# A change to a kernel

A Trainium2 kernel in raw Bass. Each change is traced through the code before it is run; then its result is given, and at the end why.

## The kernel

This version passes the check below. Parts that the changes do not touch are left out, as marked.

~~~python
from contextlib import ExitStack
import concourse.bass as bass
from concourse import mybir
ALU = mybir.AluOpType
ACT = mybir.ActivationFunctionType
AX = mybir.AxisListType
F32 = mybir.dt.float32
BF16 = mybir.dt.bfloat16
I32 = mybir.dt.int32
U8 = mybir.dt.uint8
P = 128
HEADS = 4
EPS = 1e-5
CLIP = 10.0
GRP = 4
GPI = 4
LEAD = 2 * GRP
TPI = GRP * GPI
NODE_BITS, NORMAL_BIT = 13, 27
LOW_BITS = 7
ANY_NODE = (1 << NODE_BITS) - 1
class Chain:
    def __init__(self, eng, sem):
        self.eng, self.sem, self.n = eng, sem, 0
    def __call__(self, ins):
        ins.then_inc(self.sem, 1)
        self.n += 1
    def wait(self, but=0):
        if self.n > but:
            self.eng.wait_ge(self.sem, self.n - but)
    def link(self, ins):
        self(ins)
        self.wait()
def gnn_kernel(nc, x, src, dst, qW, kW, vW, W_gcn, b_gcn, W_lin, b_lin, out):
    N, D = x.shape
    E = src.shape[0]
    DH = D // HEADS
    MSG = D + HEADS
    NB = -(-N // P)
    NS = NB + 1
    FULL = N // P
    REST = N - FULL * P
    NCOL = -(-E // (P * TPI)) * TPI
    LAST = E - (P - 1) * NCOL
    PAD_KEY = NB * P
    NT = -(-((E + NB * (P - 1)) // P) // TPI) * TPI
    NTP = NT + TPI
    GROUPS = NT // P + 1
    TAIL = NT - (GROUPS - 1) * P
    HT = NTP // 2
    ITERS = NT // TPI
    LANE = 1024
    HALF = LANE // 2
    IN_LANE = LANE.bit_length() - 1
    ALONE = 5
    ACROSS = P.bit_length() - 1
    TURNS = HALF // P
    NEVER = (1 << NORMAL_BIT) | (ANY_NODE << NODE_BITS)
    SIDE = 64
    FIRST_ROWS = 4
# ... lines 61 to 63 left out
    PER = NS // 5
    UNIT = PER // 2
    CHUNKS = [(b, b + PER) for b in range(0, NS, PER)]
    assert NS == 5 * PER and PER == 2 * UNIT
    BACK = P * NCOL // LANE
    ctx = ExitStack()
    with ctx:
        def sb(name, shape, dt=F32):
            return ctx.enter_context(nc.sbuf_tensor(name, shape, dt))
        def ps(name):
            return ctx.enter_context(nc.psum_tensor(name, [P, 512], F32))
        def sem(name):
            return ctx.enter_context(nc.semaphore(name))
        kv_table = nc.dram_tensor("kv_table", [NS * P, 2 * D], F32, kind="Internal").ap()
        g_table = nc.dram_tensor("g_table", [NS * P, D], F32, kind="Internal").ap()
        list0 = nc.dram_tensor("list0", [P * NCOL], I32, kind="Internal").ap()
        list1 = nc.dram_tensor("list1", [P * NCOL, 2], I32, kind="Internal").ap()
        X = sb("X", [P, NS, D])
        H = sb("H", [P, NS, D])
        Q = sb("Q", [P, NS, D])
        T1 = sb("T1", [P, NS, D])
        sums = sb("sums", [P, NS, MSG])
        G = sb("G", [P, NS, D])
# ... lines 87 to 120 left out
        ident = sb("ident", [P, P])
# ... lines 122 to 125 left out
        gl_w = sb("gl_w", [D, 2 * D])
        bias2 = sb("bias2", [P, 2, D])
# ... lines 128 to 143 left out
        dinv = sb("dinv", [P, NS])
        stage = sb("stage", [P, 2, UNIT, D])
        hT = sb("hT", [D, 2, P])
# ... lines 147 to 161 left out
        psA = [ps("psA0"), ps("psA1")]
        psB = [ps("psB0"), ps("psB1")]
# ... lines 164 to 209 left out
        s_degroot = sem("degree_root")
        s_dinv = sem("degree_inverse_root")
        s_pstage = [sem("p_staged0"), sem("p_staged1")]
        s_pT = [sem("p_turned0"), sem("p_turned1")]
        s_phT = [sem("p_kept0"), sem("p_kept1")]
        s_pmm = [sem("p_product0"), sem("p_product1")]
        s_pq = [sem("p_first_out0"), sem("p_first_out1")]
        s_pkv = [sem("p_second_out0"), sem("p_second_out1")]
        s_tab = [[sem("table0_a"), sem("table0_b")], [sem("table1_a"), sem("table1_b")]]
        s_hots = sem("degree_hots")
        s_degmm = sem("degree_products")
        s_rows = sem("rows_loaded")
        s_rowf = sem("rows_float")
        s_rowT = sem("rows_turned")
# ... lines 224 to 238 left out
        s_msg = sem("messages_made")
        s_part = [sem("bucket_parts0"), sem("bucket_parts1")]
        s_y = sem("final_exp_in")
        s_ye = sem("final_exp_out")
        s_esq = sem("final_squares")
        s_den = sem("denominators")
        s_addend = sem("addends_made")
        s_fin = sem("result_made")
        s_out = sem("result_stored")
        s_pool = sem("pool_waited")
        def per_p(flat, n=NCOL):
            return flat.rearrange("(p c) -> p c", c=n)
        def wide(t, b0, b1):
            return t[:, b0:b1].rearrange("p (b a) -> p b a", a=1).to_broadcast([P, b1 - b0, D])
        block = ctx.enter_context(nc.Block())
        @block.sync
        def _(sp):
            sp.wait_ge(s_pads, 1)
            body = (P - 1) * NCOL
            sp.dma_start(src_i[0:P - 1, :], per_p(src[0:body])).then_inc(s_edges, 16)
            sp.dma_start(src_i[P - 1:P, 0:LAST], src[body:E].rearrange("(p c) -> p c", p=1)).then_inc(s_edges, 16)
            sp.dma_start(dst_i[0:P - 1, :], per_p(dst[0:body])).then_inc(s_edges, 16)
            sp.dma_start(dst_i[P - 1:P, 0:LAST], dst[body:E].rearrange("(p c) -> p c", p=1)).then_inc(s_edges, 16)
            sp.dma_start(nxt_i[0:P - 1, :], per_p(dst[1:body + 1])).then_inc(s_edges, 16)
            sp.dma_start(nxt_i[P - 1:P, 0:LAST - 1], dst[body + 1:E].rearrange("(p c) -> p c", p=1)).then_inc(s_edges, 16)
            sp.dma_start(X[:, 0:FULL, :], x[0:FULL * P, :].rearrange("(b p) d -> p b d", p=P)).then_inc(s_x, 16)
            sp.dma_start(X[0:REST, FULL, :], x[FULL * P:N, :]).then_inc(s_x, 16)
            def store_table(k, table):
                blocks = table.rearrange("(b p) w -> p b w", p=P)
                with sp.Fori(0, NS // PER) as i:
                    for u in range(2):
                        sp.wait_ge(s_pkv[k], i * PER + (u + 1) * UNIT)
                        at = i * PER + u * UNIT
                        sp.dma_start(blocks[:, bass.ds(at, UNIT), :],
                                     G[:, bass.ds(at, UNIT), :] if k else
                                     kv_stage[:, u * UNIT:(u + 1) * UNIT, :]).then_inc(s_tab[k][u], 16)
            store_table(0, kv_table)
            for h in range(2):
                sp.wait_ge(s_lane[1][h], ACROSS + 1)
                cut = slice(h * HALF, (h + 1) * HALF)
                sp.dma_start(list0.rearrange("(p c) -> p c", c=LANE)[:, cut],
                             keys[0][0:BACK, cut].bitcast(I32)).then_inc(s_list0, 16)
            store_table(1, g_table)
            for n, (b0, b1) in enumerate(CHUNKS):
                sp.wait_ge(s_fin, n + 1)
                full = min(b1, FULL)
                sp.dma_start(out[b0 * P:full * P, :].rearrange("(b p) d -> p b d", p=P), T1[:, b0:full, :]).then_inc(s_out, 16)
            sp.dma_start(out[FULL * P:N, :], T1[0:REST, FULL, :]).then_inc(s_out, 16)
            sp.wait_ge(s_out, 16 * (len(CHUNKS) + 1))
        @block.gpsimd
        def _(pool):
            nc.gpsimd.iota(iota_t, [[1, NTP]], base=0, channel_multiplier=0,
                           allow_small_or_imprecise_dtypes=True).then_inc(s_iota, 1)
            nc.gpsimd.iota(iota_n[:], [[1, P]], base=0, channel_multiplier=0,
                           allow_small_or_imprecise_dtypes=True).then_inc(s_iota, 1)
            nc.gpsimd.iota(diff[:], [[1, P]], base=0, channel_multiplier=-1,
                           allow_small_or_imprecise_dtypes=True).then_inc(s_iota, 1)
            nc.gpsimd.iota(tile_iota[:], [[P, GROUPS]], base=0, channel_multiplier=1,
                           allow_small_or_imprecise_dtypes=True).then_inc(s_iota, 1)
            nc.gpsimd.iota(lane_i[:], [[0, 1]], base=0, channel_multiplier=1).then_inc(s_iota, 1)
            def gather_list(k):
                pool.wait_ge(s_rowidx, 1)
                for g in range(GROUPS):
                    T = P if g < GROUPS - 1 else TAIL
                    nc.gpsimd.indirect_dma_start(
                        out=rows[0:T, g, :] if k else rows[0:T, g, 0:P], out_offset=None,
                        in_=list1.rearrange("(r l) k -> r (l k)", l=P) if k else list0.rearrange("(r l) -> r l", l=P),
                        in_offset=bass.IndirectOffsetOnAxis(ap=tile_row_i[0:T, k, g:g + 1], axis=0)
                    ).then_inc(s_rows if k else s_rows0[g // FIRST_ROWS], 16)
            def gather_list1():
                pool.wait_ge(s_list1, 16)
                gather_list(1)
            def gathers(k, table, width, free, after_first=None):
                def one(i, first):
                    for g in range(GPI):
                        pool.wait_ge(s_idx[k], i * GPI + (g + 1))
                        if not first:
                            pool.wait_ge(free, i * GPI + (g + 1 - GPI))
                        pool.sem_inc(s_pool, 1)
                        for j in range(GRP):
                            n = g * GRP + j
                            nc.gpsimd.indirect_dma_start(
                                out=got[:, n, 0:width], out_offset=None, in_=table,
                                in_offset=bass.IndirectOffsetOnAxis(ap=idx_ring[:, n:n + 1], axis=0)).then_inc(s_got[k][g], 16)
                one(0, True)
                if after_first:
# ... lines 325 to 327 left out
            def stage_tiles(k):
                def one(i, first):
                    for u in range(2):
                        if k:
                            pool.wait_ge(s_act[k], i + 1)
                            pool.sem_inc(s_pool, 1)
                        if not first:
                            pool.wait_ge(s_pT[k], i * PER + ((u + 1) * UNIT - PER))
                            pool.sem_inc(s_pool, 1)
                        nc.gpsimd.tensor_copy(stage[:, u, :, :].rearrange("p b d -> p (b d)"),
                                              H[:, bass.ds(i * PER + u * UNIT, UNIT), :].rearrange("p b d -> p (b d)")
                                              ).then_inc(s_pstage[k], 1)
# ... lines 340 to 344 left out
            def row_sums(total, values):
                n, at = D // 2, values
                while n > 3:
                    chain.link(nc.gpsimd.tensor_tensor(Q[:, :, 0:n], at[:, :, 0:n], at[:, :, n:2 * n], ALU.add))
                    n, at = n // 2, Q
                chain.link(nc.gpsimd.tensor_tensor(Q[:, :, 0:3], Q[:, :, 0:3], Q[:, :, 3:6], ALU.add))
                column = total[:].rearrange("p (b a) -> p b a", a=1)
                chain.link(nc.gpsimd.tensor_tensor(column, Q[:, :, 0:1], Q[:, :, 1:2], ALU.add))
                chain.link(nc.gpsimd.tensor_tensor(column, column, Q[:, :, 2:3], ALU.add))
# ... lines 354 to 358 left out
            row_sums(var, Q)
            nc.gpsimd.tensor_scalar(var[:], var[:], 1.0 / D, EPS, ALU.mult, ALU.add).then_inc(s_var[0], 1)
            pool.wait_ge(s_stat, 1)
            nc.gpsimd.tensor_tensor(H[:, :, :], H[:, :, :], wide(rstd, 0, NS), ALU.mult).then_inc(s_scaled, 1)
            pool.wait_ge(s_scaled, 1)
            nc.gpsimd.tensor_scalar(H[:, :, :], H[:, :, :], 0.0, None, ALU.max).then_inc(s_act[0], 1)
# ... lines 365 to 369 left out
            for h in range(2):
                pool.wait_ge(s_tab[0][h], 16 * (NS // PER))
            gathers(0, kv_table, 2 * D, s_msg, gather_list1)
            stage_tiles(1)
            for h in range(2):
                pool.wait_ge(s_tab[1][h], 16 * (NS // PER))
            gathers(1, g_table, D, s_part[1])
            for n, (b0, b1) in enumerate(CHUNKS):
# ... lines 378 to 383 left out
        def _(act):
# ... lines 385 to 388 left out
            for n, w in enumerate((W_gcn, W_lin)):
                act.dma_start(gl_w[:, n * D:(n + 1) * D], w).then_inc(s_w, 16)
            for n, b in enumerate((b_gcn, b_lin)):
                act.dma_start(bias2[:, n, :], b.rearrange("(a d) -> a d", a=1).to_broadcast([P, D])).then_inc(s_w, 16)
            def root_of(k, n):
                cut = bass.ds(n * PER, PER) if k else slice(0, NS)
                act.wait_ge(s_var[k], n + 1)
                nc.scalar.activation(rstd[:, cut], var[:, cut], ACT.Sqrt).then_inc(s_root[k], 1)
            def count_above(k, key_i, buckets):
                for b in buckets:
                    a.wait(1)
                    a(nc.scalar.activation(sign_out[:, a.n % 2, :], key_i[:], ACT.Sign, bias=bounds[:, b:b + 1],
                                           accum_out=over[:, k, b:b + 1]))
            def sort_turns(k, between):
                for s in range(ACROSS):
                    for h in range(2):
                        cut = slice(h * HALF, (h + 1) * HALF)
                        act.wait_ge(s_lane[k][h], s + 1)
                        nc.scalar.activation(plain[:, cut], keys[0][:, cut], ACT.Copy,
# ... lines 408 to 414 left out
            def projection(k):
                def keep_turned(b, j, first):
                    act.wait_ge(s_pT[k], b + 1)
                    if not (first and j < 2):
                        act.wait_ge(s_pmm[k], b - 1)
                    nc.scalar.copy(hT[:, j % 2, :], psA[j % 2][0:D, 0:P]).then_inc(s_phT[k], 1)
                def products(b, j, i, first):
                    bank = psB[j % 2]
                    act.wait_ge(s_pmm[k], b + 1)
                    nc.scalar.copy(Q[:, bass.ds(b, 1), :].rearrange("p a d -> p (a d)"),
                                   bank[:, D:2 * D] if k else bank[:, 0:D]).then_inc(s_pq[k], 1)
                    if k == 0:
                        if j % UNIT == 0 and not first:
                            act.wait_ge(s_tab[k][j // UNIT], i * 16)
                        nc.scalar.copy(kv_stage[:, j, :], bank[:, D:3 * D]).then_inc(s_pkv[k], 1)
                    else:
                        nc.scalar.activation(G[:, bass.ds(b, 1), :].rearrange("p a d -> p (a d)"), bank[:, 0:D], ACT.Copy,
                                             scale=dinv[:, bass.ds(b, 1)]).then_inc(s_pkv[k], 1)
                def chunk(i, first=False, last=False):
                    keep_turned(i * PER, 0, first)
                    for j in range(PER):
                        if j + 1 < PER:
                            keep_turned(i * PER + (j + 1), j + 1, first)
                        products(i * PER + j, j, i, first)
                        if k and j == UNIT and not last:
                            root_of(1, i + 1)
                return chunk
            def feed(k, i, g):
                nc.scalar.copy(idx_ring[:, g * GRP:(g + 1) * GRP],
                               partner[:, bass.ds(i * TPI + g * GRP, GRP)]).then_inc(s_idx[k], 1)
            act.wait_ge(s_const, 1)
            act.wait_ge(s_edges, 16 * 6)
# ... lines 447 to 463 left out
            def between(s):
                if s < len(CHUNKS):
                    project_chunk(s, s == 0)
                    count_above(1, dst_i, range(early + s * (NB - early) // len(CHUNKS),
                                                early + (s + 1) * (NB - early) // len(CHUNKS)))
# ... lines 469 to 472 left out
            def attention(i, first):
                for g in range(GPI):
                    p = g % 2
                    G0 = i * GPI + g
                    act.wait_ge(s_got[0][g], i * 64 + 64)
                    feed(0, i + 1, g)
                    act.wait_ge(s_score, G0 + 1)
                    if not (first and g < 2):
                        act.wait_ge(s_part[0], G0 - 1)
                    nc.scalar.activation(msg[:, p, :, D:MSG],
                                         score[:, p, :].rearrange("p (t h) -> p t h", h=HEADS),
                                         ACT.Exp).then_inc(s_exp, 1)
                    act.wait_ge(s_hotp, G0 + 3)
                    act.wait_ge(s_q, G0 + 1)
                    nc.scalar.copy(hotT[:, p, :], turned_hot[p]).then_inc(s_hotT, 1)
                    widen((g + 2) % 4, G0 + 2, first and g < 2)
            def widen(place, G0, first):
                act.wait_ge(s_hot[0], G0 + 1)
                if not first:
                    act.wait_ge(s_part[0], G0 - (GPI - 1))
                nc.scalar.copy(hot[:, place, :, :], hot_b[:, place, :, :]).then_inc(s_wide, 1)
            for u in range(2):
                act.wait_ge(s_tab[0][u], 16 * (NS // PER))
            for n in range(2):
                act.wait_ge(s_hotp, n + 1)
                nc.scalar.copy(hotT[:, n, :], turned_hot[n]).then_inc(s_hotT, 1)
                widen(n, n, True)
            attention(0, True)
            with act.Fori(1, ITERS) as i:
                attention(i, False)
            act.wait_ge(s_degr, 1)
            nc.scalar.activation(root[:], deg[:], ACT.Sqrt).then_inc(s_degroot, 1)
            root_of(1, 0)
            act.wait_ge(s_dinv, 1)
            act.wait_ge(s_list1, 16)
            project_chunk = projection(1)
            project_chunk(0, first=True)
            with act.Fori(1, len(CHUNKS) - 1) as i:
                project_chunk(i)
            project_chunk(len(CHUNKS) - 1, last=True)
            act.wait_ge(s_rowk, GROUPS)
            for g in range(GPI):
                feed(1, 0, g)
            with act.Fori(0, ITERS) as i:
                for g in range(GPI):
                    act.wait_ge(s_got[1][g], i * 64 + 64)
                    feed(1, i + 1, g)
            for n, (b0, b1) in enumerate(CHUNKS):
                act.wait_ge(s_y, n + 1)
                nc.scalar.activation(H[:, b0:b1, :], G[:, b0:b1, :], ACT.Exp).then_inc(s_ye, 1)
                act.wait_ge(s_ye, n + 1)
                nc.scalar.activation(G[:, b0:b1, :], H[:, b0:b1, :], ACT.Square, bias=ones[:, 0:1]).then_inc(s_esq, 1)
                act.wait_ge(s_esq, n + 1)
                nc.scalar.activation(G[:, b0:b1, :], G[:, b0:b1, :], ACT.Identity, bias=ones[:, 0:1]).then_inc(s_den, 1)
        @block.tensor
        def _(pe):
            pe.wait_ge(s_const, 1)
# ... lines 530 to 544 left out
            pe.wait_ge(s_flagd, 1)
            nc.tensor.matmul(psD[:, 0:1], ones[:], flag[:, 0:1], start=True, stop=True).then_inc(s_flagp, 1)
            pe.wait_ge(s_flag, 1)
            unsorted = pe.value_load(flag_i[0:1, 0:1], min_val=0, max_val=1)
            with pe.If(unsorted > 0):
                sort_turns(0, lambda s: None)
            with pe.Else():
                pe.wait_ge(s_flag, 1)
            def projection(k, weights, width):
                def turn(b, j, i, first):
                    if j % UNIT == 0:
                        pe.wait_ge(s_pstage[k], i * 2 + (j // UNIT + 1))
                    if not (first and j < 2):
                        pe.wait_ge(s_phT[k], b - 1)
                    nc.tensor.transpose(psA[j % 2][0:D, 0:P], stage[:, j // UNIT, j % UNIT, :], ident[:]).then_inc(s_pT[k], 1)
                def chunk(i, first):
                    turn(i * PER, 0, i, first)
                    for j in range(PER):
                        b = i * PER + j
                        if j + 1 < PER:
                            turn(b + 1, j + 1, i, first)
                        pe.wait_ge(s_phT[k], b + 1)
                        if not (first and j < 2):
                            pe.wait_ge(s_pkv[k], b - 1)
                        nc.tensor.matmul(psB[j % 2][:, 0:width], hT[:, j % 2, :], weights[:, 0:width],
                                         start=True, stop=True).then_inc(s_pmm[k], 1)
                return chunk
            pe.wait_ge(s_w, 16 * 7)
            project_chunk = projection(0, qkv_w, 3 * D)
            def between(s):
                if s < len(CHUNKS):
                    project_chunk(s, s == 0)
                if s == len(CHUNKS) - 1:
                    pe.wait_ge(s_a, 2 * NB)
                    nc.tensor.matmul(psE[:, 0:2 * NB], ones[:], over[:, :, :].rearrange("p k b -> p (k b)"),
                                     start=True, stop=True).then_inc(s_above, 1)
                if s == len(CHUNKS):
                    pe.wait_ge(s_cols, 2)
                    nc.tensor.transpose(psE[:, P:2 * P], tile_end[:, :, :].rearrange("p k b -> p (k b)"), ident[:])
                    nc.tensor.transpose(psE[:, 2 * P:3 * P], shift[:, :, :].rearrange("p k b -> p (k b)"),
                                        ident[:]).then_inc(s_colT, 1)
                if s == len(CHUNKS) + 1:
                    pe.wait_ge(s_begun, 1)
# ... lines 588 to 598 left out
            for h in range(2):
                n_rows = FIRST_ROWS if h == 0 else GROUPS - FIRST_ROWS
                pe.wait_ge(s_rows0[h], 16 * n_rows)
                for n in range(n_rows):
                    g = h * FIRST_ROWS + n
                    T = P if g < GROUPS - 1 else TAIL
                    mm = nc.tensor.transpose(psA[h][:, n * P:n * P + T], rows[0:T, g, 0:P].bitcast(F32), ident[0:T, 0:T])
                mm.then_inc(s_turned0, 1)
            def turn_hot(g, G0):
                pe.wait_ge(s_hot[0], G0 + 1)
                for j in range(GRP):
                    mm = nc.tensor.transpose(turned_hot[g % 2][:, j * P:(j + 1) * P], hot_b[:, g, j, :], ident_b[:])
                mm.then_inc(s_hotp, 1)
            regs = [pe.alloc_register(f"tile_bucket{j}") for j in range(TPI)]
            def load_buckets(at, n):
                pe.load(regs[0:n], tile_b0[0:1, bass.ds(at, n)])
                return [pe.snap(r, min_val=0, max_val=NB) for r in regs[0:n]]
            def queries(p, buckets, G0):
                pe.wait_ge(s_hotT, G0 + 1)
                for j in range(GRP):
                    b = buckets[j]
                    mm = nc.tensor.matmul(psB[p][:, j * D:(j + 1) * D], hotT[:, p, j * P:(j + 1) * P],
                                          Q[:, bass.ds(b, 1), :].rearrange("p a d -> p (a d)"), start=True, stop=True)
                mm.then_inc(s_q, 1)
            def attention(i, first):
                buckets = load_buckets(i * TPI + (LEAD + GRP), TPI)
                for g in range(GPI):
                    p = g % 2
                    G0 = i * GPI + g
                    if not (first and g == 0):
                        pe.wait_ge(s_prod, G0)
                    queries(1 - p, buckets[g * GRP:(g + 1) * GRP], G0 + 1)
                    pe.wait_ge(s_hotT, G0 + 1)
                    turn_hot((g + 2) % 4, G0 + 2)
                    pe.wait_ge(s_hots, G0 + 1)
                    for j in range(GRP):
                        mm = nc.tensor.matmul(psD[:, 0:NS], low_hot[:, j, :], bkt_hot[:, j, :],
                                              start=False, stop=False, skip_group_check=True)
                    mm.then_inc(s_degmm, 1)
                    pe.wait_ge(s_msg, G0 + 1)
                    pe.wait_ge(s_wide, G0 + 1)
                    if not (first and g < 2):
                        pe.wait_ge(s_add[0], G0 * GRP + (1 - GRP))
                    for j in range(GRP):
                        mm = nc.tensor.matmul(psC[p][:, j * MSG:(j + 1) * MSG], hot[:, g, j, :], msg[:, p, j, :],
                                              start=True, stop=True)
                    mm.then_inc(s_part[0], 1)
            pe.wait_ge(s_tiled, 1)
            nc.tensor.matmul(psD[:, 0:NS], zero_b[:], zero_b[:, 0:NS], start=True, stop=False, skip_group_check=True)
            turn_hot(0, 0)
            turn_hot(1, 1)
            queries(0, load_buckets(LEAD, GRP), 0)
            attention(0, True)
            with pe.Fori(1, ITERS) as i:
                attention(i, False)
            project_chunk = projection(1, gl_w, 2 * D)
            project_chunk(0, True)
            with pe.Fori(1, len(CHUNKS)) as i:
                project_chunk(i, False)
            for g in range(GROUPS):
                T = P if g < GROUPS - 1 else TAIL
                pe.wait_ge(s_rowf, g + 1)
                if g >= 2:
                    pe.wait_ge(s_rowk, g - 1)
                nc.tensor.transpose(psA[g % 2][:, 0:T], rows_f[0:T, 0:2 * P:2], ident[0:T, 0:T])
                nc.tensor.transpose(psA[g % 2][:, P:P + T], rows_f[0:T, 1:2 * P:2],
                                    ident[0:T, 0:T]).then_inc(s_rowT, 1)
            def convolve(i, first):
                for g in range(GPI):
                    p = g % 2
                    G0 = i * GPI + g
                    pe.wait_ge(s_hot[1], G0 + 1)
                    pe.wait_ge(s_got[1][g], i * 64 + 64)
                    if not (first and g < 2):
                        pe.wait_ge(s_add[1], G0 * GRP + (1 - GRP))
                    for j in range(GRP):
                        mm = nc.tensor.matmul(psC[p][:, j * D:(j + 1) * D], hot[:, g, j, :],
                                              got[:, g * GRP + j, 0:D], start=True, stop=True)
                    mm.then_inc(s_part[1], 1)
            convolve(0, True)
            with pe.Fori(1, ITERS) as i:
                convolve(i, False)
        @block.vector
        def _(dve):
            v = Chain(dve, s_v)
            for t in (src_i[:], dst_i[:], nxt_i):
                nc.vector.memset(t, PAD_KEY)
            nc.vector.memset(X[:, FULL:NS, :], 0.0)
# ... lines 687 to 699 left out
            v.link(nc.vector.memset(signs[:, ACROSS:ACROSS + 1], 1.0))
            nc.vector.tensor_scalar(bounds[:], iota_n[:, 0:NB], -float(P), 0.5 - P, ALU.mult, ALU.add).then_inc(s_const, 1)
            dve.wait_ge(s_const, 1)
            def pack(key, partner_of):
                ki = keys[0].bitcast(I32)
                nc.vector.memset(ki[:, NCOL:LANE], NEVER)
                v.link(nc.vector.tensor_scalar(ki[:, 0:NCOL], key[:], NODE_BITS, 1 << NORMAL_BIT,
                                               ALU.logical_shift_left, ALU.bitwise_or))
                v.link(nc.vector.tensor_tensor(ki[:, 0:NCOL], ki[:, 0:NCOL], partner_of[:], ALU.bitwise_or))
# ... lines 709 to 782 left out
            def shared_rows():
# ... lines 784 to 801 left out
                for k in range(2):
                    nc.vector.tensor_tensor_scan(tile_end[:, k, 0:NS], ones[:, 0:NS], n_tile[:, k, :], 0.0,
                                                 ALU.mult, ALU.add).then_inc(s_cols, 1)
            def buckets_begun():
                dve.wait_ge(s_colT, 1)
                v.link(nc.vector.tensor_copy(cols[:, 0:1], psE[:, P:P + 1]))
                v.link(nc.vector.tensor_copy(cols[:, 1:2], psE[:, 2 * P:2 * P + 1]))
                nc.vector.tensor_scalar(begun, iota_t, cols[:, 0:1], None, ALU.is_ge).then_inc(s_begun, 1)
            def mean_off(b0, b1):
                cut = slice(b0, b1)
                v.link(nc.vector.tensor_reduce(mean[:, cut], X[:, cut, :], AX.X, ALU.add))
                v.link(nc.vector.tensor_scalar(mean[:, cut], mean[:, cut], 1.0 / D, None, ALU.mult))
                return nc.vector.tensor_tensor(H[:, cut, :], X[:, cut, :], wide(mean, b0, b1), ALU.subtract)
            def variance(k, b0, b1):
                cut = slice(b0, b1)
                v.link(nc.vector.tensor_reduce(var[:, cut], T1[:, cut, :], AX.X, ALU.add))
                nc.vector.tensor_scalar(var[:, cut], var[:, cut], 1.0 / D, EPS, ALU.mult, ALU.add).then_inc(s_var[k], 1)
            def inverse_root(k, b0, b1, n=0):
                dve.wait_ge(s_root[k], n + 1)
                return nc.vector.reciprocal(rstd[:, b0:b1], rstd[:, b0:b1])
# ... lines 822 to 850 left out
            def between(s):
                if s < 0:
                    inverse_root(0, 0, NS).then_inc(s_stat, 1)
                if s == len(CHUNKS):
                    shared_rows()
                if s == len(CHUNKS) + 1:
                    buckets_begun()
# ... lines 858 to 891 left out
            def keep_rows(base):
                dve.wait_ge(s_rows, 16 * GROUPS)
                for g in range(GROUPS + 1):
                    T = P if g < GROUPS - 1 else TAIL
                    if g < GROUPS:
                        if g >= 1:
                            dve.wait_ge(s_rowT, g)
                        nc.vector.tensor_copy(rows_f[0:T, :], rows[0:T, g, :]).then_inc(s_rowf, 1)
                    if g >= 1:
                        T = P if g - 1 < GROUPS - 1 else TAIL
                        dve.wait_ge(s_rowT, g)
                        c = slice((g - 1) * P, (g - 1) * P + T)
                        nc.vector.tensor_tensor(key_l[:, c], psA[(g - 1) % 2][:, 0:T], base[:, c], ALU.subtract)
                        nc.vector.tensor_copy(partner[:, c], psA[(g - 1) % 2][:, P:P + T]).then_inc(s_rowk, 1)
                dve.wait_ge(s_rowk, GROUPS)
            def one_hots(k, g, i, off):
                for j in range(GRP):
                    ins = nc.vector.tensor_scalar((hot if k else hot_b)[:, g, j, :], (iota_n if k else iota_b)[:],
                                                  key_l[:, bass.ds(i * TPI + (off * GRP + j), 1)], None, ALU.is_equal)
                ins.then_inc(s_hot[k], 1)
            regs = [dve.alloc_register(f"tile_bucket{j}") for j in range(TPI)]
            def load_buckets(tile_b, at, n):
                dve.load(regs[0:n], tile_b[0:1, bass.ds(at, n)])
                return [dve.snap(r, min_val=0, max_val=NB) for r in regs[0:n]]
            def add_part(k, bucket, width, p, j, G0):
                at = sums[:, bass.ds(bucket, 1), 0:width].rearrange("p a d -> p (a d)")
                dve.wait_ge(s_add[k], G0 * GRP + (j + 1))
                nc.vector.tensor_tensor(at, at, psC[p][:, j * width:(j + 1) * width], ALU.add).then_inc(s_add[k], 1)
            def add_parts(k, buckets, width, p, G0):
                dve.wait_ge(s_part[k], G0 + 1)
                for j in range(GRP):
                    add_part(k, buckets[j], width, p, j, G0)
            def attention(i, first):
                buckets = load_buckets(tile_b0, i * TPI, TPI)
                for g in range(GPI):
                    p = g % 2
                    G0 = i * GPI + g
                    ahead = (g + 3) % 4
                    def one_hot(j):
                        return nc.vector.tensor_scalar(hot_b[:, ahead, j, :], iota_b[:],
                                                       key_l[:, bass.ds(i * TPI + ((g + 3) * GRP + j), 1)], None, ALU.is_equal)
                    def low_one_hot(j):
                        return nc.vector.tensor_scalar(low_hot[:, j, :], iota_b[:],
                                                       low_b[:, bass.ds(i * TPI + (g * GRP + j), 1)], None, ALU.is_equal)
                    def add(j):
                        if not (first and g < 2):
                            add_part(0, buckets[g * GRP + j], MSG, p, j, G0 - 2)
                    dve.wait_ge(s_q, G0 + 1)
                    dve.wait_ge(s_got[0][g], i * 64 + 64)
                    rows4 = got[:, g * GRP:(g + 1) * GRP, :]
                    nc.vector.tensor_tensor(prod, psB[p][:, 0:GRP * D].rearrange("p (t d) -> p t d", d=D),
                                            rows4[:, :, 0:D], ALU.mult).then_inc(s_prod, 1)
                    if not (first and g < 2):
                        dve.wait_ge(s_part[0], G0 - 1)
                    add(0)
                    if not (first and g == 0):
                        dve.wait_ge(s_degmm, G0)
                    columns = bkt_b[:, bass.ds(i * TPI + g * GRP, GRP)].rearrange("p (c a) -> p c a", a=1)
                    nc.vector.tensor_tensor(
                        bkt_hot[:], iota_b[:, 0:NS].rearrange("p (a n) -> p a n", a=1).to_broadcast([P, GRP, NS]),
                        columns.to_broadcast([P, GRP, NS]), ALU.is_equal)
                    add(1)
                    dve.wait_ge(s_prod, G0 + 1)
                    if not (first and g < 2):
                        dve.wait_ge(s_exp, G0 - 1)
                    nc.vector.tensor_reduce(score[:, p, :], prod.rearrange("p t (h d) -> p (t h) d", d=DH),
                                            AX.X, ALU.add).then_inc(s_red, 1)
                    add(2)
                    low_one_hot(0)
                    dve.wait_ge(s_red, G0 + 1)
                    nc.vector.tensor_scalar(score[:, p, :], score[:, p, :], -CLIP, CLIP, ALU.max, ALU.min
                                            ).then_inc(s_score, 1)
                    low_one_hot(1)
                    add(3)
                    low_one_hot(2)
                    low_one_hot(3).then_inc(s_hots, 1)
                    if not (first and g == 0):
                        dve.wait_ge(s_hotp, G0)
                        dve.wait_ge(s_wide, G0)
                    for j in range(GRP):
                        ins = one_hot(j)
                    ins.then_inc(s_hot[0], 1)
                    dve.wait_ge(s_exp, G0 + 1)
                    nc.vector.tensor_tensor(
                        msg[:, p, :, 0:D].rearrange("p t (h d) -> p t h d", h=HEADS),
                        rows4[:, :, D:2 * D].rearrange("p t (h d) -> p t h d", h=HEADS),
                        msg[:, p, :, D:MSG].rearrange("p t (h a) -> p t h a", a=1).to_broadcast([P, GRP, HEADS, DH]),
                        ALU.mult).then_inc(s_msg, 1)
            one_hots(0, 0, 0, 0)
            one_hots(0, 1, 0, 1)
# ... lines 982 to 996 left out
            dve.wait_ge(s_degroot, 1)
            nc.vector.reciprocal(dinv[:], root[:]).then_inc(s_dinv, 1)
            for n in range(len(CHUNKS) + 1):
                if n < len(CHUNKS):
                    b0, b1 = CHUNKS[n]
                    v.link(nc.vector.tensor_tensor(
                        T1[:, b0:b1, :].rearrange("p b (h d) -> p b h d", h=HEADS),
                        sums[:, b0:b1, 0:D].rearrange("p b (h d) -> p b h d", h=HEADS),
                        weights[:, b0:b1, :].rearrange("p b (h a) -> p b h a", a=1).to_broadcast([P, PER, HEADS, DH]),
                        ALU.mult))
                    v.link(nc.vector.tensor_tensor(X[:, b0:b1, :], X[:, b0:b1, :], T1[:, b0:b1, :], ALU.add))
                    v.link(mean_off(b0, b1))
                    v.link(nc.vector.tensor_tensor(T1[:, b0:b1, :], H[:, b0:b1, :], H[:, b0:b1, :], ALU.mult))
                    variance(1, b0, b1)
                if n >= 1:
                    b0, b1 = CHUNKS[n - 1]
                    v.link(inverse_root(1, b0, b1, n - 1))
                    nc.vector.scalar_tensor_tensor(out=H[:, b0:b1, :], in0=H[:, b0:b1, :], scalar=0.0,
                                                   in1=wide(rstd, b0, b1), op0=ALU.max, op1=ALU.mult).then_inc(s_act[1], 1)
            nc.vector.memset(sums[:, :, :], 0.0).then_inc(s_add[1], 1)
            keep_rows(base1)
            dve.wait_ge(s_w, 16 * 7)
            dve.wait_ge(s_pkv[1], NS)
            v.link(nc.vector.tensor_tensor(bias2[:, 0, :], bias2[:, 0, :], bias2[:, 1, :], ALU.add))
            def convolve(i, first, addend):
                buckets = load_buckets(tile_b1, i * TPI + (LEAD - GRP), TPI)
                for g in range(GPI):
                    p = g % 2
                    G0 = i * GPI + g
                    if not first:
                        dve.wait_ge(s_part[1], G0 - (GPI - 1))
                    one_hots(1, g, i, g)
                    if addend and g < 2:
                        at = Q[:, bass.ds(i, 1), :].rearrange("p a d -> p (a d)")
                        if g == 0:
                            nc.vector.scalar_tensor_tensor(
                                out=at, in0=G[:, bass.ds(i, 1), :].rearrange("p a d -> p (a d)"),
                                scalar=dinv[:, bass.ds(i, 1)], in1=at, op0=ALU.mult, op1=ALU.add).then_inc(s_addend, 1)
                        else:
                            dve.wait_ge(s_addend, i * 2 + 1)
                            nc.vector.tensor_tensor(at, at, bias2[:, 0, :], ALU.add).then_inc(s_addend, 1)
                    if not (first and g == 0):
                        add_parts(1, buckets[g * GRP:(g + 1) * GRP], D, 1 - p, G0 - 1)
            convolve(0, True, True)
            with dve.Fori(1, NS) as i:
                convolve(i, False, True)
            with dve.Fori(NS, ITERS) as i:
                convolve(i, False, False)
            add_parts(1, load_buckets(tile_b1, NT + (LEAD - GRP), GRP), D, last % 2, last)
            dve.wait_ge(s_add[1], NT + 1)
            dve.wait_ge(s_addend, 2 * NS)
            for n in range(len(CHUNKS) + 1):
                if n < len(CHUNKS):
                    b0, b1 = CHUNKS[n]
                    y = T1[:, b0:b1, :]
                    v.link(nc.vector.tensor_tensor(y, sums[:, b0:b1, 0:D], wide(dinv, b0, b1), ALU.mult))
                    v.link(nc.vector.tensor_tensor(y, y, Q[:, b0:b1, :], ALU.add))
                    nc.vector.tensor_scalar(G[:, b0:b1, :], y, 20.0, None, ALU.min).then_inc(s_y, 1)
# ... lines 1055 to 1060 left out
_INS = ["x", "src", "dst", "L0_gnn_qW", "L0_gnn_kW", "L0_gnn_vW", "L1_gnn_W_gcn", "L1_gnn_b_gcn",
        "L1_gnn_W_lin", "L1_gnn_b_lin"]
def kernel(**inputs):
# ... lines 1064 to 1069 left out
    for name in _INS:
        a = _np.ascontiguousarray(inputs[name])
        arrays[f"in_{name}"] = a
        args.append(nc.dram_tensor(f"in_{name}", a.shape, _mybir.dt.from_np(a.dtype), kind="ExternalInput").ap())
    args.append(nc.dram_tensor("out_x", inputs["x"].shape, _mybir.dt.float32, kind="ExternalOutput").ap())
# ... lines 1075 to 1078 left out
~~~

## The check

Each version is built for the chip and then run in the instruction-level simulator with its race detector on. The run must end, and the outputs must be finite and agree with the reference within bounds. A version can fail by a data race, a semaphore race, a deadlock, NaN or inf, wrong values, a read of memory that it has not written, or a refusal by the build. The simulator fills memory that was never written with NaN and refuses most reads of bytes that still belong to an earlier tile. The race detector takes semaphore waits and drains, with what follows from them, as order. Queue order serves between TensorE's matmuls and transposes, except in the row-tile case below; on another engine it does not order a compute instruction's write after an earlier compute instruction's read, whatever the distance. It also counts as data races, when nothing orders them, two engines on one PSUM bank and 32-partition quadrant, reads included; two matmuls from different row tiles of one tiling mode into one bank and quadrant; and two Pool instructions in which different Q7 cores both read or both write the same 16 partitions, the cores being counted from each operand's start partition. A wait on an engine's compute instruction covers its earlier compute instructions. Most reads of SBUF or PSUM bytes last written under another tensor's name are refused, padding included.

## Change 1, to the kernel above

~~~diff
--- before.py
+++ after.py
@@ -213,8 +213,14 @@
         s_pT = [sem("p_turned0"), sem("p_turned1")]
         s_phT = [sem("p_kept0"), sem("p_kept1")]
         s_pmm = [sem("p_product0"), sem("p_product1")]
-        s_pq = [sem("p_first_out0"), sem("p_first_out1")]
-        s_pkv = [sem("p_second_out0"), sem("p_second_out1")]
+        s_pq = sem("queries_kept")
+        s_pkv = [sem("table_rows_made0"), sem("table_rows_made1")]
+        s_sstage = sem("skip_staged")
+        s_sT = sem("skip_turned")
+        s_shT = sem("skip_turned_kept")
+        s_smm = sem("skip_product")
+        s_center = sem("means_subtracted")
+        s_square = sem("squares_made")
         s_tab = [[sem("table0_a"), sem("table0_b")], [sem("table1_a"), sem("table1_b")]]
         s_hots = sem("degree_hots")
         s_degmm = sem("degree_products")
@@ -242,6 +248,7 @@
         s_ye = sem("final_exp_out")
         s_esq = sem("final_squares")
         s_den = sem("denominators")
+        s_skip = sem("skip_and_self_loop")
         s_addend = sem("addends_made")
         s_fin = sem("result_made")
         s_out = sem("result_stored")
@@ -394,6 +401,11 @@
                 cut = bass.ds(n * PER, PER) if k else slice(0, NS)
                 act.wait_ge(s_var[k], n + 1)
                 nc.scalar.activation(rstd[:, cut], var[:, cut], ACT.Sqrt).then_inc(s_root[k], 1)
+            def square(n):
+                cut = bass.ds(n * PER, PER)
+                act.wait_ge(s_center, n + 1)
+                nc.scalar.activation(T1[:, cut, :].rearrange("p b d -> p (b d)"), H[:, cut, :].rearrange("p b d -> p (b d)"),
+                                     ACT.Square).then_inc(s_square, 1)
             def count_above(k, key_i, buckets):
                 for b in buckets:
                     a.wait(1)
@@ -421,9 +433,8 @@
                 def products(b, j, i, first):
                     bank = psB[j % 2]
                     act.wait_ge(s_pmm[k], b + 1)
-                    nc.scalar.copy(Q[:, bass.ds(b, 1), :].rearrange("p a d -> p (a d)"),
-                                   bank[:, D:2 * D] if k else bank[:, 0:D]).then_inc(s_pq[k], 1)
                     if k == 0:
+                        nc.scalar.copy(Q[:, bass.ds(b, 1), :].rearrange("p a d -> p (a d)"), bank[:, 0:D]).then_inc(s_pq, 1)
                         if j % UNIT == 0 and not first:
                             act.wait_ge(s_tab[k][j // UNIT], i * 16)
                         nc.scalar.copy(kv_stage[:, j, :], bank[:, D:3 * D]).then_inc(s_pkv[k], 1)
@@ -436,6 +447,8 @@
                         if j + 1 < PER:
                             keep_turned(i * PER + (j + 1), j + 1, first)
                         products(i * PER + j, j, i, first)
+                        if k and j == 1 and not last:
+                            square(i + 1)
                         if k and j == UNIT and not last:
                             root_of(1, i + 1)
                 return chunk
@@ -502,6 +515,7 @@
                 attention(i, False)
             act.wait_ge(s_degr, 1)
             nc.scalar.activation(root[:], deg[:], ACT.Sqrt).then_inc(s_degroot, 1)
+            square(0)
             root_of(1, 0)
             act.wait_ge(s_dinv, 1)
             act.wait_ge(s_list1, 16)
@@ -513,10 +527,25 @@
             act.wait_ge(s_rowk, GROUPS)
             for g in range(GPI):
                 feed(1, 0, g)
-            with act.Fori(0, ITERS) as i:
+            def feeds(i, skip, first=False):
                 for g in range(GPI):
                     act.wait_ge(s_got[1][g], i * 64 + 64)
                     feed(1, i + 1, g)
+                    if skip and g == 0:
+                        if not first:
+                            act.wait_ge(s_sT, i)
+                        nc.scalar.copy(stage[:, 0, 0, :], H[:, bass.ds(i, 1), :].rearrange("p a d -> p (a d)")
+                                       ).then_inc(s_sstage, 1)
+                    if skip and g == 2:
+                        act.wait_ge(s_sT, i + 1)
+                        if not first:
+                            act.wait_ge(s_smm, i)
+                        nc.scalar.copy(hT[:, 0, :], psA[0][0:D, 0:P]).then_inc(s_shT, 1)
+            feeds(0, True, True)
+            with act.Fori(1, NS) as i:
+                feeds(i, True)
+            with act.Fori(NS, ITERS) as i:
+                feeds(i, False)
             for n, (b0, b1) in enumerate(CHUNKS):
                 act.wait_ge(s_y, n + 1)
                 nc.scalar.activation(H[:, b0:b1, :], G[:, b0:b1, :], ACT.Exp).then_inc(s_ye, 1)
@@ -651,7 +680,7 @@
             attention(0, True)
             with pe.Fori(1, ITERS) as i:
                 attention(i, False)
-            project_chunk = projection(1, gl_w, 2 * D)
+            project_chunk = projection(1, gl_w, D)
             project_chunk(0, True)
             with pe.Fori(1, len(CHUNKS)) as i:
                 project_chunk(i, False)
@@ -663,7 +692,7 @@
                 nc.tensor.transpose(psA[g % 2][:, 0:T], rows_f[0:T, 0:2 * P:2], ident[0:T, 0:T])
                 nc.tensor.transpose(psA[g % 2][:, P:P + T], rows_f[0:T, 1:2 * P:2],
                                     ident[0:T, 0:T]).then_inc(s_rowT, 1)
-            def convolve(i, first):
+            def convolve(i, first, skip):
                 for g in range(GPI):
                     p = g % 2
                     G0 = i * GPI + g
@@ -675,9 +704,22 @@
                         mm = nc.tensor.matmul(psC[p][:, j * D:(j + 1) * D], hot[:, g, j, :],
                                               got[:, g * GRP + j, 0:D], start=True, stop=True)
                     mm.then_inc(s_part[1], 1)
-            convolve(0, True)
-            with pe.Fori(1, ITERS) as i:
-                convolve(i, False)
+                    if skip and g == 1:
+                        pe.wait_ge(s_sstage, i + 1)
+                        if not first:
+                            pe.wait_ge(s_shT, i)
+                        nc.tensor.transpose(psA[0][0:D, 0:P], stage[:, 0, 0, :], ident[:]).then_inc(s_sT, 1)
+                    if skip and g == 3:
+                        pe.wait_ge(s_shT, i + 1)
+                        if not first:
+                            pe.wait_ge(s_skip, i)
+                        nc.tensor.matmul(psB[0][:, 0:D], hT[:, 0, :], gl_w[:, D:2 * D], start=True, stop=True
+                                         ).then_inc(s_smm, 1)
+            convolve(0, True, True)
+            with pe.Fori(1, NS) as i:
+                convolve(i, False, True)
+            with pe.Fori(NS, ITERS) as i:
+                convolve(i, False, False)
         @block.vector
         def _(dve):
             v = Chain(dve, s_v)
@@ -1005,8 +1047,8 @@
                         weights[:, b0:b1, :].rearrange("p b (h a) -> p b h a", a=1).to_broadcast([P, PER, HEADS, DH]),
                         ALU.mult))
                     v.link(nc.vector.tensor_tensor(X[:, b0:b1, :], X[:, b0:b1, :], T1[:, b0:b1, :], ALU.add))
-                    v.link(mean_off(b0, b1))
-                    v.link(nc.vector.tensor_tensor(T1[:, b0:b1, :], H[:, b0:b1, :], H[:, b0:b1, :], ALU.mult))
+                    mean_off(b0, b1).then_inc(s_center, 1)
+                    dve.wait_ge(s_square, n + 1)
                     variance(1, b0, b1)
                 if n >= 1:
                     b0, b1 = CHUNKS[n - 1]
@@ -1018,6 +1060,16 @@
             dve.wait_ge(s_w, 16 * 7)
             dve.wait_ge(s_pkv[1], NS)
             v.link(nc.vector.tensor_tensor(bias2[:, 0, :], bias2[:, 0, :], bias2[:, 1, :], ALU.add))
+            def skip_branch(b, step):
+                at = Q[:, bass.ds(b, 1), :].rearrange("p a d -> p (a d)")
+                if step == 0:
+                    dve.wait_ge(s_smm, b + 1)
+                    nc.vector.scalar_tensor_tensor(
+                        out=at, in0=G[:, bass.ds(b, 1), :].rearrange("p a d -> p (a d)"), scalar=dinv[:, bass.ds(b, 1)],
+                        in1=psB[0][:, 0:D], op0=ALU.mult, op1=ALU.add).then_inc(s_skip, 1)
+                else:
+                    dve.wait_ge(s_skip, b + 1)
+                    nc.vector.tensor_tensor(at, at, bias2[:, 0, :], ALU.add).then_inc(s_addend, 1)
             def convolve(i, first, addend):
                 buckets = load_buckets(tile_b1, i * TPI + (LEAD - GRP), TPI)
                 for g in range(GPI):
@@ -1026,25 +1078,20 @@
                     if not first:
                         dve.wait_ge(s_part[1], G0 - (GPI - 1))
                     one_hots(1, g, i, g)
-                    if addend and g < 2:
-                        at = Q[:, bass.ds(i, 1), :].rearrange("p a d -> p (a d)")
-                        if g == 0:
-                            nc.vector.scalar_tensor_tensor(
-                                out=at, in0=G[:, bass.ds(i, 1), :].rearrange("p a d -> p (a d)"),
-                                scalar=dinv[:, bass.ds(i, 1)], in1=at, op0=ALU.mult, op1=ALU.add).then_inc(s_addend, 1)
-                        else:
-                            dve.wait_ge(s_addend, i * 2 + 1)
-                            nc.vector.tensor_tensor(at, at, bias2[:, 0, :], ALU.add).then_inc(s_addend, 1)
+                    if addend and g < 2 and not (first and g < 2):
+                        skip_branch(i - 1, g)
                     if not (first and g == 0):
                         add_parts(1, buckets[g * GRP:(g + 1) * GRP], D, 1 - p, G0 - 1)
             convolve(0, True, True)
             with dve.Fori(1, NS) as i:
                 convolve(i, False, True)
+            skip_branch(NS - 1, 0)
+            skip_branch(NS - 1, 1)
             with dve.Fori(NS, ITERS) as i:
                 convolve(i, False, False)
             add_parts(1, load_buckets(tile_b1, NT + (LEAD - GRP), GRP), D, last % 2, last)
             dve.wait_ge(s_add[1], NT + 1)
-            dve.wait_ge(s_addend, 2 * NS)
+            dve.wait_ge(s_addend, NS)
             for n in range(len(CHUNKS) + 1):
                 if n < len(CHUNKS):
                     b0, b1 = CHUNKS[n]
~~~

### Trace

1. The hunks in order.
- Semaphores: `s_pq` becomes single; `s_sstage`, `s_sT`, `s_shT`, `s_smm`, `s_center`, `s_square` are added.
- `s_skip` is added.
- `square(n)`: ScalarE reads `H[:, cut]`, writes `T1[:, cut]`, waits `s_center`, increments `s_square`.
- `products`: the `Q` copy stays only for `k == 0`.
- `square(i + 1)` goes in at `j == 1` of the second projection.
- `square(0)` goes in before `root_of(1, 0)`.
- `feeds`: ScalarE copies `H[:, i]` to `stage[:, 0, 0, :]` at g=0 and `psA[0]` to `hT[:, 0, :]` at g=2, for i below `NS`.
- TensorE: projection width goes from `2 * D` to `D`.
- TensorE `convolve`: a transpose into `psA[0]` at g=1 and a matmul into `psB[0]` with `gl_w[:, D:2 * D]` at g=3.
- VectorE: its squaring gives way to `s_center` and `s_square`.
- `skip_branch` writes `Q[:, b]` from `G`, `dinv`, `psB[0]`; the last addend wait becomes `NS`.

2. Sizes. `load_buckets` uses `max_val=NB`, `NS = 5 * PER`, `PER = 2 * UNIT`, so `NS` is a multiple of 10 and there are five chunks. The actual shapes are not printed. No SBUF or PSUM is added; six semaphores net are added (seven new, one of `s_pq` gone). The Trainium skill, "Trainium Kernel Development and Optimization", gives 256 on the core, of which some are reserved; the printed lines 164 to 248 hold about a hundred and twenty.

3. Does `s_pq` as a single object break a user? The printed use is `.then_inc(s_pq, 1)`. No printed line waits on it; lines 164 to 209 and others are left out.

4. Does the square exchange deadlock? VectorE n=0: `s_center`=1, waits `s_square` 1. ScalarE runs the degree root, then `square(0)`; VectorE passed `s_degroot` earlier, so this is met. `variance` gives `s_var[1]`=1 and `root_of(1, 0)` runs. VectorE n=1: `s_center`=2, waits `s_square` 2, and only after that reaches `inverse_root(1, chunk 0)` and `s_act[1]`=1. `square(1)` sits inside `project_chunk(0, first=True)` at `j == 1`.

5. What stands before `square(1)` on ScalarE? `keep_turned(0, 0, first)` waits `s_pT[1] >= 1`. That transpose waits `pe.wait_ge(s_pstage[k], i * 2 + 1)` = 1. The Pool copy in `stage_tiles(1)` waits `pool.wait_ge(s_act[k], i + 1)` = 1. `s_act[1]` first rises in the `if n >= 1` branch of VectorE trip n=1.

6. Order within trip n=1 on VectorE: the `if n < len(CHUNKS)` block comes first, with `dve.wait_ge(s_square, n + 1)` = 2, then `variance(1, ...)`, and then the `if n >= 1` block with `.then_inc(s_act[1], 1)`. So `s_act[1]`=1 lies behind the wait for `s_square`=2.

7. Which instructions can increment `s_square`? `square(0)` gives 1. The second increment is `square(i + 1)` with i=0, reached after `keep_turned(0)`, `keep_turned(1)`, `products(0)`, `keep_turned(2)`, `products(1)`. The cycle reads:
- VectorE waits `s_square` 2 (value 1);
- ScalarE waits `s_pT[1]` 1 (value 0), ahead of `square(1)`;
- TensorE waits `s_pstage[1]` 1 (value 0);
- Pool waits `s_act[1]` 1 (value 0), which VectorE gives only after its wait.
Each link is a wait on the engine's own stream, ahead of the instruction that would release the next one.

8. Does the old code share this shape, which would suggest a misreading? There, trip n=1 computed `variance` on chunk 1 alone, then waited `s_root[1]` 1, given by `root_of(1, 0)` outside the projection, and raised `s_act[1]`=1. `root_of(1, 1)` inside chunk 0 is awaited only in trip n=2, after `s_act[1]`=1. The root lags by one trip; the square does not. The new wait needs chunk n's square before the activation of chunk n-1, while ScalarE makes that square while projecting chunk n-1, which needs that activation.

9. Could an unseen line break the cycle? The driver of `stage_tiles` (lines 340 to 344) is left out. The printed `one(i, first)` waits on `s_act[k]` whenever `k` is 1, first trip included. The only printed increment of `s_act[1]` is the one in step 6; `s_act[0]` is a separate entry. `s_pT[1]` and `s_pstage[1]` are separate from the `k = 0` entries, so the first projection does not pre-fill them. `s_square` is new, and the diff shows every use. `PER` is at least 2, so `j == 1` exists, though it is never reached.

10. Is a race met before the stall? `square(0)` reads `H` chunk 0, written by `mean_off`, and waits on that instruction through `s_center`. It writes `T1` chunk 0, last read by the linked add into `X`, an earlier VectorE instruction that the same wait covers. `variance` reads `T1` after `s_square` 1. In trip n=1, `mean_off` on chunk 1 reads `X` after a link and writes `H` chunk 1, as before. The later rewrite of `H` chunk 0 follows `s_square` 1. These accesses are all ordered.

11. Could the build refuse first? `square` uses `bass.ds(n * PER, PER)` with a loop register, and `rearrange("p b d -> p (b d)")` over contiguous rows of SBUF. `skip_branch` step 0 has one PSUM tensor input, `psB[0]`, with `G` and the pointer scalar in SBUF at partition 0; the Trainium skill, "PSUM — Partial Sum Buffer", allows VectorE one PSUM tensor input. The matmul writes `D` fp32 columns into one bank. One more `Fori` loop each on ScalarE and TensorE takes registers; whether that exhausts them, the Trainium skill does not say.

12. The skip branch, behind the stall, briefly. Trip i: `s_sstage` i+1, `s_sT` i+1, `s_shT` i+1, `s_smm` i+1, then VectorE in trip i+1 raises `s_skip` to i+1; the matmul of trip i waits `s_skip` i, given at g=0 of VectorE's trip i. `s_addend` ends at `NS`, matching the wait. First writes: `stage[:, 0, 0]` follows `s_rowk` and the `s_pmm[1]` waits that cover the projection transposes; `psA[0]` follows `s_hot[1]`, which VectorE gives after `keep_rows`; `psB[0]` follows `s_shT`, which covers ScalarE's earlier reads. No further fault shows here.

13. Weighing. The four-engine cycle of steps 5 to 7 holds on every schedule and arises in VectorE trip n=1, before any skip-branch code. The accesses that run before it are ordered by step 10, and the operands in step 11 are legal, leaving only a small chance of a build refusal over registers. The run is expected to stop with VectorE waiting on `s_square` 2 and ScalarE on `s_pT[1]` 1: a deadlock.

Verdict before the run: it deadlocks (chance of passing: 2 in 100).

### Result

The version deadlocked.

~~~text
DeadlockException: Deadlock detected!
simulate(): machine quiescent with 36 timeline(s) still parked — deadlock:
  core 0 I-1427: parked on SemWait { wait: SyncWait { sync_type: semaphore, id: 169, ant_name: Some("p_turned1"), wait_mode: sem_ge_imm, wait_value: Some(1), wait_reg: None }, receive_overhead_ns: 8 }
  core 0 I-3013: parked on SemWait { wait: SyncWait { sync_type: semaphore, id: 167, ant_name: Some("p_staged1"), wait_mode: sem_ge_imm, wait_value: Some(1), wait_reg: None }, receive_overhead_ns: 29 }
  core 0 I-409: parked on SemWait { wait: SyncWait { sync_type: semaphore, id: 124, ant_name: Some("activations1"), wait_mode: sem_ge_imm, wait_value: Some(1), wait_reg: None }, receive_overhead_ns: 8 }
[cut]
~~~

## Trying a fix

Steps 5 to 7 found it: the parked waits `p_turned1` 1, `p_staged1` 1 and `activations1` 1 are that cycle's ScalarE, TensorE and Pool links; VectorE's line is cut. `s_act[1]` must rise before the wait on `s_square`, keeping ScalarE's square placement.

~~~diff
--- before.py
+++ after.py
@@ -1049,6 +1049,4 @@
                     v.link(nc.vector.tensor_tensor(X[:, b0:b1, :], X[:, b0:b1, :], T1[:, b0:b1, :], ALU.add))
                     mean_off(b0, b1).then_inc(s_center, 1)
-                    dve.wait_ge(s_square, n + 1)
-                    variance(1, b0, b1)
                 if n >= 1:
                     b0, b1 = CHUNKS[n - 1]
@@ -1056,4 +1054,7 @@
                     nc.vector.scalar_tensor_tensor(out=H[:, b0:b1, :], in0=H[:, b0:b1, :], scalar=0.0,
                                                    in1=wide(rstd, b0, b1), op0=ALU.max, op1=ALU.mult).then_inc(s_act[1], 1)
+                if n < len(CHUNKS):
+                    dve.wait_ge(s_square, n + 1)
+                    variance(1, *CHUNKS[n])
             nc.vector.memset(sums[:, :, :], 0.0).then_inc(s_add[1], 1)
             keep_rows(base1)
~~~

Trip n now raises `s_center` to n+1 and `s_act[1]` to n before it waits for `s_square` n+1, so chunk n-1's projection can reach `square(n)`. `root_of(1, n)` then gets `s_var[1]` n+1. Rewriting `H` of chunk n-1 stays behind `s_square` n, awaited one trip earlier. The five squares match five waits. The skip branch's exchanges, which have not yet run, remain the chief risk; their counts and buffer reuses recount cleanly, so a pass is likely. Chance of passing: 90 in 100.

The patched version passed the check.

The pass confirms that the new order ends the cycle and that the skip branch, now reached, holds in the simulator; the patched version was not run on a chip. It cures the fault, with every square kept on ScalarE; VectorE's variance of a chunk now follows the previous chunk's activation. Placing `square(i + 1)` before `keep_turned(i * PER, 0, first)` would also break the cycle, untested. Tying `activations1` to `s_act[1]` is likely, since that declaration is left out.

## Why change 1 failed

The rule comes from the code: an instruction placed behind a wait on its own engine cannot help to meet that wait. In the earlier kernel VectorE squared `H` itself, so nothing from ScalarE's second projection stood before the first increment of `s_act[1]`. A chip would hang too (not run): the Trainium skill, "Debugging Trainium Hangs", names unsatisfiable semaphore waits as a cause of hangs.

The trace in hindsight. Steps 5 to 7 decided it. Step 2 counts the added semaphores rightly, but it is false in calling lines 164 to 248 printed: lines 164 to 209 and 224 to 238 are left out, so its "about a hundred and twenty" is an unchecked estimate. The highest id in the printed message is 169, below 256. Steps 3 and 9 rested on left-out lines; the result shows that none broke the cycle or the build. The register doubt of step 11 is settled, since the build succeeded. Step 12 found no further fault in the skip branch, and the patched version passes with that branch unchanged.

To carry over. When work moves from one engine into another engine's pipelined loop, list what the new producer waits on before each increment, and check for every trip that none of it depends, directly or through other engines, on a signal that the consumer gives only after its new wait for that increment.
